# A change to a kernel

A Trainium2 kernel in Tile for eight cores. Each change is traced through the code before it is run; then its result is given, and at the end why.

## The inputs

From the reference program:

~~~python
kernel_name = 'mk_prb_d1_jaxref_r2_63489b'
~~~

The reference program's inputs, by name, type and shape, before any split over the cores:

~~~text
L0_attn_x: bfloat16 [8, 1024, 512]
L0_attn_W_in: bfloat16 [512, 2048]
L0_attn_conv_w: bfloat16 [1024, 1, 4]
L0_attn_conv_b: bfloat16 [1024]
L0_attn_W_x: bfloat16 [1024, 33]
L0_attn_A_log: bfloat16 [1024, 16]
L0_attn_D_param: bfloat16 [1024]
L0_attn_dt_bias: bfloat16 [1024]
L0_attn_W_out: bfloat16 [1024, 512]
L0_ffn_w_gate: bfloat16 [1408, 512]
L0_ffn_w_up: bfloat16 [1408, 512]
L0_ffn_w_down: bfloat16 [512, 1408]
~~~

## The kernel

This version passes the check below.

~~~python
import bisect
import numpy as np
import concourse.bass as bass
from concourse import mybir
from concourse.libnrt import (
    PhysicalAddress,
    get_dma_mask_from_physical,
    logical_to_physical_core_id,
)
dt = mybir.dt
BF, F32, I32, U16 = dt.bfloat16, dt.float32, dt.int32, dt.uint16
AF = mybir.ActivationFunctionType
ALU = mybir.AluOpType
AX = mybir.AxisListType
GROUPS = [list(range(8))]
CORES = ("core_a", "core_b", "hbm")
MAGIC = 1.5 * 2.0**22
TIE = 1.0 - 2.0**-21
def input_shard_spec():
    return {
        "L0_attn_x": (CORES, None, None),
        "L0_ffn_w_gate": (CORES, None),
        "L0_ffn_w_up": (CORES, None),
        "L0_ffn_w_down": (CORES, None),
    }
def kernel(tc, ins, outs):
    nc = tc.nc
    out = outs[0]
    T, DM, DI, NS, NI = 1024, 512, 1024, 16, 1408
    KD = DI // 128
    KM = DM // 128
    TT = T // 128
    CH = 512
    CHUNKS = [(0, 512), (512, 256), (768, 256)]
    SG = 4
    JB = 88
    x_d = ins["L0_attn_x"]
    cD = nc.dram_tensor("c_rows", [NS, T], BF)
    zD = nc.dram_tensor("z_rows", [128, KD, T], BF)
    xcD = nc.dram_tensor("xc_rows", [128, KD, T], BF)
    ident_d = nc.inline_tensor(np.eye(128, dtype=np.float32), name="ident_f32")
    v, act, pool_e, pe, sp = nc.vector, nc.scalar, nc.gpsimd, nc.tensor, nc.sync
    with (
        tc.sbuf_pool(name="const", bufs=1) as cp,
        tc.psum_pool(name="ps", bufs=1) as pp,
    ):
        def bank(tag, dtype=F32, shape=None):
            bufs = {"g": 3, "bu": 3, "y": 2}[tag]
            if shape is None:
                shape = [128, 512] if dtype == F32 else [128, 1024]
            return pp.tile(shape, dtype, tag=tag, bufs=bufs, name="ps_" + tag)
        rot = [0]
        def anybank(dtype=F32, shape=None):
            rot[0] += 1
            return bank(["bu", "y", "bu", "y", "bu"][rot[0] % 5], dtype, shape)
        ident = cp.tile([128, 128], BF, name="ident")
        pool_e.dma_start(out=ident[:], in_=ident_d[:])
        alog = cp.tile([128, KD * NS], BF, name="alog")
        Aneg = cp.tile([128, KD * NS], F32, name="Aneg")
        cb_b = cp.tile([128, KD], BF, name="cb_b")
        cbias = cp.tile([128, KD], F32, name="cbias")
        dp_b = cp.tile([128, KD], BF, name="dp_b")
        db_b = cp.tile([128, KD], BF, name="db_b")
        dbias = cp.tile([128, KD], F32, name="dbias")
        cw_b = cp.tile([128, KD, 4], BF, name="cw_b")
        wx = cp.tile([128, KD, 33], BF, name="wx")
        diagD = cp.tile([128, KD, 128], BF, name="diagD")
        state = cp.tile([128, KD * NS], F32, name="state")
        xqT = cp.tile([128, KM, T], BF, name="xqT")
        dtt = cp.tile([128, KD, T], BF, name="dtt")
        uT = cp.tile([128, TT, DI], BF, name="uT")
        uTv = uT[:].rearrange("p t (k q) -> p t k q", k=KD)
        Bt = cp.tile([128, TT, NS], F32, name="Bt")
        mine = cp.tile([128, 2112], BF, name="mine", tag="mine")
        def make_diag_b(c0, n, g):
            d = cp.tile([128, CH // 128, SG, 128], BF, name="dB", bufs=NS // SG)
            for t in range(n // 128):
                for s in range(SG):
                    scal = Bt[:, c0 // 128 + t, g * SG + s : g * SG + s + 1]
                    if c0 == 0:
                        v.tensor_scalar(d[:, t, s, :], ident[:], scal, None, ALU.mult)
                    else:
                        act.activation(d[:, t, s, :], ident[:], AF.Copy, scale=scal)
            return d
        def load_c(c0, n, g):
            b = cp.tile([128, SG, CH], BF, name="cB", bufs=NS // SG)
            sp.dma_start(out=b[:, :, 0:n], in_=cD[g * SG : g * SG + SG, c0 : c0 + n].partition_broadcast(128))
            return b
        with tc.sbuf_pool(name="front", bufs=1) as fp:
            xin = fp.tile([128, TT, DM], BF, name="xin")
            for h in range(2):
                sp.dma_start(
                    out=xin[:, 4 * h : 4 * h + 4, :],
                    in_=x_d[0, 512 * h : 512 * h + 512, :].rearrange("(a p) f -> p a f", p=128),
                )
            win_d = ins["L0_attn_W_in"].rearrange("(k p) n -> p k n", p=128)
            winx = fp.tile([128, KM, DI], BF, name="win")
            act.dma_start(out=winx[:], in_=win_d[:, :, 0:DI])
            sp.dma_start(out=cw_b[:], in_=ins["L0_attn_conv_w"].rearrange("(p k) o c -> p k (o c)", k=KD))
            sp.dma_start(out=cb_b[:], in_=ins["L0_attn_conv_b"].rearrange("(p k) -> p k", k=KD))
            sp.dma_start(out=db_b[:], in_=ins["L0_attn_dt_bias"].rearrange("(p k) -> p k", k=KD))
            sp.dma_start(out=dp_b[:], in_=ins["L0_attn_D_param"].rearrange("(p k) -> p k", k=KD))
            sp.dma_start(out=wx[:], in_=ins["L0_attn_W_x"].rearrange("(p k) s -> p k s", k=KD))
            wgu = fp.tile([88, 4, DM], BF, name="wgu")
            sp.dma_start(out=wgu[:, 0:2, :], in_=ins["L0_ffn_w_gate"].rearrange("(e p) f -> p e f", p=88))
            sp.dma_start(out=wgu[:, 2:4, :], in_=ins["L0_ffn_w_up"].rearrange("(e p) f -> p e f", p=88))
            wd = fp.tile([64, NI], BF, name="wd")
            sp.dma_start(out=wd[:], in_=ins["L0_ffn_w_down"][:, :])
            sp.dma_start(out=alog[:], in_=ins["L0_attn_A_log"].rearrange("(p k) s -> p (k s)", k=KD))
            xnT = fp.tile([128, KM, T], BF, name="xnT")
            stats = fp.tile([128, TT, 6], F32, name="stats")
            mv = fp.tile([128, TT, 2], F32, name="mv")
            rstd = fp.tile([128, TT], F32, name="rstd")
            nmr = fp.tile([128, TT], F32, name="nmr")
            xq_scale = fp.tile([128, TT, 32], F32, name="xq_scale")
            xq_rinv = fp.tile([128, TT, 32], F32, name="xq_rinv")
            eps = fp.tile([128, 1], F32, name="eps")
            v.memset(eps[:], 1e-5)
            for h in range(2):
                hs = slice(4 * h, 4 * h + 4)
                for t in range(4 * h, 4 * h + 4):
                    v.bn_stats(stats[:, t, :], xin[:, t, :])
                    v.bn_aggr(mv[:, t, :], stats[:, t, :])
                act.activation(rstd[:, hs], mv[:, hs, 1], AF.Sqrt, bias=eps[:])
                v.reciprocal(rstd[:, hs], rstd[:, hs])
                v.scalar_tensor_tensor(nmr[:, hs], mv[:, hs, 0], -1.0, rstd[:, hs], ALU.mult, ALU.mult)
                for t in range(4 * h, 4 * h + 4):
                    xnb = fp.tile([128, DM], BF, name="xnb", bufs=2)
                    act.activation(xnb[:], xin[:, t, :], AF.Identity, scale=rstd[:, t : t + 1], bias=nmr[:, t : t + 1])
                    tp = bank("g", BF, [128, KM, 128])
                    for k in range(KM):
                        pe.transpose(tp[:, k, :], xnb[:, 128 * k : 128 * k + 128], ident[:])
                    v.tensor_copy(xnT[:, :, 128 * t : 128 * t + 128], tp[:])
            v.tensor_copy(cbias[:], cb_b[:])
            v.tensor_copy(dbias[:], db_b[:])
            wxr = fp.tile([128, KD, 128], BF, name="wxr")
            v.tensor_copy(wxr[:], wx[:, :, 32:33].to_broadcast([128, KD, 128]))
            xc = fp.tile([128, KD, T], BF, name="xc")
            wxv = winx[:].rearrange("p m (q k) -> p m k q", k=KD)
            for k in range(KD):
                cwd = fp.tile([128, 4, 128], BF, name="cwd", bufs=2)
                pool_e.tensor_tensor(
                    cwd[:],
                    ident[:].unsqueeze(1).to_broadcast([128, 4, 128]),
                    cw_b[:, k].unsqueeze(2).to_broadcast([128, 4, 128]),
                    ALU.mult,
                )
                xbp = fp.tile([128, T + 4], BF, name="xbp", bufs=3)
                v.memset(xbp[:, 0:4], 0.0)
                for c in range(2):
                    ps = anybank()
                    for m in range(KM):
                        pe.matmul(ps[:], wxv[:, m, k, :], xnT[:, m, 512 * c : 512 * c + 512], start=(m == 0), stop=(m == KM - 1))
                    (act.copy if c else v.tensor_copy)(xbp[:, 4 + c * 512 : 516 + c * 512], ps[:])
                    ps2 = anybank()
                    for j in range(4):
                        pe.matmul(ps2[:], cwd[:, j, :], xbp[:, 1 + j + c * 512 : 513 + j + c * 512], start=(j == 0), stop=(j == 3))
                    act.activation(xc[:, k, 512 * c : 512 * c + 512], ps2[:], AF.Silu, bias=cbias[:, k : k + 1])
            def quant32(src, dst, nb, P, e_eng, tg, nbuf):
                s3 = src.rearrange("p (b j) -> p b j", j=16)
                t3 = lambda a: a.rearrange("p (b j) -> p b j", j=16)
                scale = fp.tile([128, 32], F32, name=tg + "q_s", bufs=2)[0:P, 0:nb]
                rinv = fp.tile([128, 32], F32, name=tg + "q_r", bufs=2)[0:P, 0:nb]
                va = fp.tile([128, 512], F32, name=tg + "q_v", bufs=nbuf)[0:P, 0 : nb * 16]
                ma = fp.tile([128, 512], F32, name=tg + "q_m", bufs=nbuf)[0:P, 0 : nb * 16]
                v.tensor_reduce(scale, s3, axis=AX.X, op=ALU.max, apply_absolute_value=True)
                v.tensor_scalar(scale, scale, 1.0 / 6.0, 1e-12, ALU.mult, ALU.max)
                v.reciprocal(rinv, scale)
                v.tensor_scalar(rinv, rinv, TIE, None, ALU.mult)
                e_eng.tensor_tensor(t3(va), s3, rinv.unsqueeze(2).to_broadcast([P, nb, 16]), ALU.mult)
                v.tensor_scalar(ma.bitcast(I32), va.bitcast(I32), 0x7F800000, None, ALU.bitwise_and)
                v.tensor_scalar(ma, ma, 1.0, MAGIC, ALU.max, ALU.mult)
                e_eng.tensor_tensor(va, va, ma, ALU.add)
                e_eng.tensor_tensor(va, va, ma, ALU.subtract)
                e_eng.tensor_tensor(dst, t3(va), scale.unsqueeze(2).to_broadcast([P, nb, 16]), ALU.mult)
            mgu = mine[:, 0:1408].rearrange("p (k m j b) -> p k m j b", k=KM, m=2, j=16)
            for m in range(2):
                wq = []
                for e in range(2):
                    wgq = fp.tile([88, DM], BF, name="wgq", bufs=2)
                    quant32(wgu[:, 2 * m + e, :], wgq[:].rearrange("p (b j) -> p b j", j=16), 32, 88, v, "w", 1)
                    wq.append(wgq)
                tp = bank("g", BF, [128, KM, 2, 88])
                for k in range(KM):
                    for e in range(2):
                        pe.transpose(tp[:, k, e, :], wq[e][:, 128 * k : 128 * k + 128], ident[0:88, 0:88])
                for k in range(KM):
                    v.tensor_copy(
                        mgu[:, k, m].rearrange("p j b -> p b j"),
                        tp[:, k].rearrange("p e q -> p (e q)").rearrange("p (b j) -> p b j", j=16),
                    )
            wdq = fp.tile([64, 16, JB], BF, name="wdq")
            for b0 in range(0, JB, 32):
                nb = min(32, JB - b0)
                quant32(wd[:, 16 * b0 : 16 * (b0 + nb)], wdq[:, :, b0 : b0 + nb].rearrange("p j b -> p b j"), nb, 64, v, "w", 1)
            wdqf = wdq[:].rearrange("p j b -> p (j b)")
            tp = bank("g", BF, [128, 11, 64])
            for q in range(11):
                pe.transpose(tp[:, q, :], wdqf[:, 128 * q : 128 * q + 128], ident[0:64, 0:64])
            v.tensor_copy(mine[:, 1408:2112].rearrange("p (q n) -> p q n", n=64), tp[:])
            for t in range(TT):
                xnf = fp.tile([128, DM], F32, name="xnf", bufs=2)
                act.activation(xnf[:], xin[:, t, :], AF.Identity, scale=rstd[:, t : t + 1], bias=nmr[:, t : t + 1])
                xq = fp.tile([128, DM], BF, name="xq", bufs=2)
                quant32(xnf[:], xq[:].rearrange("p (b j) -> p b j", j=16), 32, 128, pool_e, "x", 2)
                tp = bank("g", BF, [128, KM, 128])
                for k in range(KM):
                    pe.transpose(tp[:, k, :], xq[:, 128 * k : 128 * k + 128], ident[:])
                act.copy(xqT[:, :, 128 * t : 128 * t + 128], tp[:])
            ps_dt = []
            for c in range(2):
                cs = slice(c * 512, c * 512 + 512)
                ps = bank("y")
                ps_dt.append(ps)
                for k in range(KD):
                    pe.matmul(ps[:], wxr[:, k, :], xc[:, k, cs], start=(k == 0), stop=(k == KD - 1))
                psb = bank("bu")
                for t in range(4):
                    for k in range(KD):
                        pe.matmul(psb[:, NS * t : NS * t + NS], xc[:, k, 512 * c + 128 * t : 512 * c + 128 * t + 128], wx[:, k, 0:NS], start=(k == 0), stop=(k == KD - 1))
                v.tensor_copy(Bt[:, 4 * c : 4 * c + 4, :], psb[:, 0 : 4 * NS].rearrange("p (t s) -> p t s", s=NS))
                psc = bank("bu")
                for k in range(KD):
                    pe.matmul(psc[0:NS, :], wx[:, k, NS : 2 * NS], xc[:, k, cs], start=(k == 0), stop=(k == KD - 1))
                crow = fp.tile([NS, 512], BF, name="crow", bufs=2)
                v.tensor_copy(crow[:], psc[0:NS, :])
                sp.dma_start(out=cD[:, cs], in_=crow[:])
                if c == 0:
                    dB0 = [make_diag_b(0, CHUNKS[0][1], g) for g in range(NS // SG)]
            sp.dma_start(out=xcD[:, :, :], in_=xc[:])
            winz = fp.tile([128, KM, DI], BF, name="win")
            sp.dma_start(out=winz[:], in_=win_d[:, :, DI:])
            wzv = winz[:].rearrange("p m (q k) -> p m k q", k=KD)
            for c in range(2):
                cs = slice(c * 512, c * 512 + 512)
                for h in range(2):
                    zt = fp.tile([128, 4, 512], BF, name="zs", bufs=2)
                    for k in range(4 * h, 4 * h + 4):
                        ps = bank("bu")
                        for m in range(KM):
                            pe.matmul(ps[:], wzv[:, m, k, :], xnT[:, m, cs], start=(m == 0), stop=(m == KM - 1))
                        act.activation(zt[:, k - 4 * h, :], ps[:], AF.Silu)
                    sp.dma_start(out=zD[:, 4 * h : 4 * h + 4, cs], in_=zt[:])
            for c in range(2):
                cs = slice(c * 512, c * 512 + 512)
                for k in range(KD):
                    act.activation(dtt[:, k, cs], ps_dt[c][:], AF.Softplus, bias=dbias[:, k : k + 1])
                for k in range(KD):
                    u = fp.tile([128, 512], BF, name="u", bufs=2)
                    v.tensor_tensor(u[:], dtt[:, k, cs], xc[:, k, cs], ALU.mult)
                    tp = bank("bu", BF, [128, 4, 128])
                    for t in range(4):
                        pe.transpose(tp[:, t, :], u[:, 128 * t : 128 * t + 128], ident[:])
                    v.tensor_copy(uTv[:, c * 4 : c * 4 + 4, k, :], tp[:])
            act.activation(Aneg[:], alog[:], AF.Exp)
            v.tensor_scalar(Aneg[:], Aneg[:], -1.0, None, ALU.mult)
            pool_e.tensor_tensor(
                diagD[:],
                ident[:].unsqueeze(1).to_broadcast([128, KD, 128]),
                dp_b[:].unsqueeze(2).to_broadcast([128, KD, 128]),
                ALU.mult,
            )
        with tc.sbuf_pool(name="main", bufs=1, reuse_waits="tile") as mp:
            every = mp.tile([128, 8, 2112], BF, name="every", tag="big")
            wout = mp.tile([128, KD, DM], BF, name="wout")
            sp.dma_start(out=wout[:], in_=ins["L0_attn_W_out"].rearrange("(p k) n -> p k n", k=KD))
            with tc.collective(replica_groups=GROUPS, shared_outs=[every[:]], sems=1) as cc:
                cc.remote_dma_broadcast_einops(every[:], mine[:], remote_sem=cc.sems[0], repeat="R p f -> S p R f")
                cc.wait_inc(cc.sems[0], 16, acquire=[every[:]])
            ev_gu = every[:, :, 0:1408].rearrange("p r (k m j b) -> p k m j r b", k=KM, m=2, j=16)
            ev_d = every[:, :, 1408:2112].rearrange("p r (q n) -> p q r n", n=64)
            ffnx = mp.tile([128, TT, DM], F32, name="ffnx")
            NG = NS // SG
            slots = [(ci, k, g, si) for ci in range(len(CHUNKS)) for k in range(KD) for g in range(NG) for si in range(SG)]
            PER = KD * NS
            SLOT_US = {512: 1.5, 256: 0.62, 128: 0.34}
            stime = [0.0]
            for ci, _, _, _ in slots:
                stime.append(stime[-1] + SLOT_US[CHUNKS[ci][1]])
            events = {}
            def at(slot, fn):
                events.setdefault(max(slot, 0), []).append(fn)
            def at_us(t, fn):
                at(min(bisect.bisect_left(stime, t), len(slots) + 40), fn)
            dBs = {(0, g): dB0[g] for g in range(NG)}
            cBs, dAs, bus, hhs, yps, xts, zts, ygs, obs = {}, {}, {}, {}, {}, {}, {}, {}, {}
            ffn_t = {}
            def ctx(ci):
                c0, n = CHUNKS[ci]
                return c0, n, slice(c0, c0 + n), n // 128, c0 // 128
            def do_exp(j):
                ci, k, g, si = slots[j]
                c0, n, cs, nt, T0 = ctx(ci)
                col = k * NS + g * SG + si
                dA = cp.tile([128, CH], BF, name="dA", bufs=8)
                act.activation(dA[:, 0:n], dtt[:, k, cs], AF.Exp, scale=Aneg[:, col : col + 1])
                dAs[j] = dA
            def do_bu(j):
                ci, k, g, si = slots[j]
                c0, n, cs, nt, T0 = ctx(ci)
                bu = bank("bu")
                for t in range(nt):
                    pe.matmul(bu[:, 128 * t : 128 * t + 128], uTv[:, T0 + t, k, :], dBs[ci, g][:, t, si, :], start=True, stop=True)
                bus[j] = bu
            def do_scan(j):
                ci, k, g, si = slots[j]
                c0, n, cs, nt, T0 = ctx(ci)
                col = k * NS + g * SG + si
                if si == 0:
                    hhs[j // SG] = cp.tile([128, SG, CH], BF, name="hh", bufs=4)
                v.tensor_tensor_scan(
                    hhs[j // SG][:, si, 0:n], dAs.pop(j)[:, 0:n], bus.pop(j)[:, 0:n],
                    0.0 if ci == 0 else state[:, col : col + 1], ALU.mult, ALU.add,
                )
            def do_hc(G):
                ci, k, g, _ = slots[G * SG]
                c0, n, cs, nt, T0 = ctx(ci)
                hh = hhs[G]
                if ci + 1 < len(CHUNKS):
                    pool_e.tensor_copy(state[:, k * NS + g * SG : k * NS + g * SG + SG], hh[:, :, n - 1])
                final = G >= len(slots) // SG - 2
                (v if final else pool_e).tensor_tensor(hh[:, :, 0:n], hh[:, :, 0:n], cBs[ci, g][:, :, 0:n], ALU.mult)
            def do_yacc(G, si):
                ci, k, g, _ = slots[G * SG]
                c0, n, cs, nt, T0 = ctx(ci)
                if g == 0 and si == 0:
                    yps[ci, k] = bank("y")
                    pe.matmul(yps[ci, k][:, 0:n], diagD[:, k, :], xts.pop((ci, k))[:, 0:n], start=True, stop=False)
                pe.matmul(yps[ci, k][:, 0:n], ident[:], hhs[G][:, si, 0:n], start=False, stop=(g == NG - 1 and si == SG - 1))
                if si == SG - 1:
                    hhs.pop(G)
            def do_yg(ci, k):
                c0, n, cs, nt, T0 = ctx(ci)
                if k == 0:
                    ygs[ci] = mp.tile([128, KD, n], BF, name=f"yg{n}", bufs=1)
                v.tensor_tensor(ygs[ci][:, k, 0:n], yps.pop((ci, k))[:, 0:n], zts.pop((ci, k))[:, 0:n], ALU.mult)
            def do_loads(ci, k):
                c0, n, cs, nt, T0 = ctx(ci)
                zts[ci, k] = cp.tile([128, CH], BF, name="ztl", bufs=2)
                sp.dma_start(out=zts[ci, k][:, 0:n], in_=zD[:, k, cs])
                xts[ci, k] = cp.tile([128, CH], BF, name="xtl", bufs=2)
                sp.dma_start(out=xts[ci, k][:, 0:n], in_=xcD[:, k, cs])
            def ffn_mm(t, u):
                jg, m = u // 2, u % 2
                if u == 0:
                    ffn_t[t] = {
                        "h0": mp.tile([128, NI], BF, name="hg", bufs=2),
                        "h1": mp.tile([128, NI], BF, name="hu", bufs=2),
                    }
                ps = bank("g")
                for k in range(KM):
                    pe.matmul(ps[:, 0:352], xqT[:, k, 128 * t : 128 * t + 128], ev_gu[:, k, m, 4 * jg : 4 * jg + 4], start=(k == 0), stop=(k == KM - 1))
                ffn_t[t]["ps", u] = ps
            def ffn_ev(t, u):
                jg, m = u // 2, u % 2
                act.copy(ffn_t[t][f"h{m}"][:, 352 * jg : 352 * jg + 352], ffn_t[t].pop(("ps", u))[:, 0:352])
            def ffn_silu(t):
                act.activation(ffn_t[t]["h0"][:], ffn_t[t]["h0"][:], AF.Silu)
            def ffn_q1(t):
                d = ffn_t[t]
                hb = d["hb"] = mp.tile([128, NI], BF, name="hb", bufs=1)
                v.tensor_tensor(hb[:], d["h0"][:], d["h1"][:], ALU.mult)
            def ffn_q2(t):
                d = ffn_t[t]
                ha = d["ha"] = mp.tile([128, NI], BF, name="hm", bufs=1)
                m1 = d["m1"] = mp.tile([128, 704], BF, name="m1", bufs=1)
                v.tensor_scalar(ha[:].bitcast(U16), d["hb"][:].bitcast(U16), 0x7FFF, None, ALU.bitwise_and)
                v.tensor_tensor(m1[:], ha[:, 0:704], ha[:, 704:], ALU.max)
            def ffn_q3(t):
                d = ffn_t[t]
                m1 = d["m1"]
                m2 = mp.tile([128, 352], BF, name="m2", bufs=1)
                v.tensor_tensor(m2[:], m1[:, 0:352], m1[:, 352:], ALU.max)
                v.tensor_tensor(m1[:, 0:176], m2[:, 0:176], m2[:, 176:], ALU.max)
                v.tensor_tensor(m2[:, 0:88], m1[:, 0:88], m1[:, 88:176], ALU.max)
                sc = d["sc"] = mp.tile([128, 2, JB], F32, name="sc", bufs=1)
                v.tensor_scalar(sc[:, 0], m2[:, 0:88], 1.0 / 6.0, 1e-12, ALU.mult, ALU.max)
            def ffn_q4(t):
                d = ffn_t[t]
                scb = d["scb"] = mp.tile([128, 2, JB], BF, name="scb", bufs=2)
                v.reciprocal(d["sc"][:, 1], d["sc"][:, 0])
                v.tensor_copy(scb[:], d["sc"][:])
            j3 = lambda a: a.rearrange("p (j b) -> p j b", b=JB)
            def ffn_q5(t):
                d = ffn_t[t]
                hv = d["hv"] = mp.tile([128, NI], BF, name="hv", bufs=2)
                v.tensor_tensor(j3(hv[:]), j3(d["hb"][:]), d["scb"][:, 1].unsqueeze(1).to_broadcast([128, 16, JB]), ALU.mult)
            def ffn_q6(t):
                d = ffn_t[t]
                hm = d["hm"] = mp.tile([128, NI], BF, name="hm", bufs=1)
                v.tensor_scalar(hm[:].bitcast(U16), d["hv"][:].bitcast(U16), 0x7F80, None, ALU.bitwise_and)
                v.tensor_scalar(hm[:], hm[:], 1.0, 96.0, ALU.max, ALU.mult)
            def ffn_q7(t, op):
                d = ffn_t[t]
                pool_e.tensor_tensor(d["hv"][:], d["hv"][:], d["hm"][:], op)
            def ffn_q8(t):
                d = ffn_t[t]
                v.tensor_tensor(j3(d["hv"][:]), j3(d["hv"][:]), d["scb"][:, 0].unsqueeze(1).to_broadcast([128, 16, JB]), ALU.mult)
            def ffn_tr(t, h):
                d = ffn_t[t]
                if h == 0:
                    d["hT"] = mp.tile([128, 11, 128], BF, name="hT", bufs=1)
                    d["xr"] = mp.tile([128, DM], BF, name="xr", bufs=1)
                    sp.dma_start(out=d["xr"][:], in_=x_d[0, 128 * t : 128 * t + 128, :])
                q0, q1 = ((0, 6), (6, 11))[h]
                tp = d["tp", h] = bank("g", BF, [128, 6, 128])
                for q in range(q0, q1):
                    pe.transpose(tp[:, q - q0, :], d["hv"][:, 128 * q : 128 * q + 128], ident[:])
            def ffn_trc(t, h):
                d = ffn_t[t]
                q0, q1 = ((0, 6), (6, 11))[h]
                act.copy(d["hT"][:, q0:q1, :], d.pop(("tp", h))[:, 0 : q1 - q0, :])
            def ffn_dn(t, i):
                d = ffn_t[t]
                if i == 0:
                    d["po"] = bank("g")
                for q in range(4 * i, min(4 * i + 4, 11)):
                    pe.matmul(d["po"][:], d["hT"][:, q, :], ev_d[:, q], start=(q == 0), stop=False)
                if i == 2:
                    pe.matmul(d["po"][:], ident[:], d["xr"][:], start=False, stop=True)
            def ffn_out(t):
                act.copy(ffnx[:, t, :], ffn_t.pop(t)["po"][:])
            def wo_mm(ci, t, k0, k1):
                po = obs.get((ci, t))
                if po is None:
                    po = obs[ci, t] = bank("g")
                for k in range(k0, k1):
                    pe.matmul(po[:], ygs[ci][:, k, 128 * t : 128 * t + 128], wout[:, k, :], start=(k == 0), stop=(k == KD - 1))
            def wo_add(ci, t):
                c0, n, cs, nt, T0 = ctx(ci)
                if t == 0:
                    obs[ci] = cp.tile([128, CH // 128, DM], BF, name="ob", tag="mine")
                v.tensor_tensor(obs[ci][:, t, :], obs.pop((ci, t))[:], ffnx[:, T0 + t, :], ALU.add)
            def deliver(ci):
                c0, n, cs, nt, T0 = ctx(ci)
                ob = obs[ci]
                gath = mp.tile([128, 8, CH // 128, DM], BF, name="gath", tag="big")
                with tc.collective(replica_groups=GROUPS, shared_outs=[gath[:]], sems=1, stream=f"out{ci}") as cc:
                    for arm in tc.SwitchCoreId([mybir.EngineType.Pool], n=128):
                        r = arm.logical % 8
                        root = logical_to_physical_core_id(arm.logical - r, arm.node_id_4)
                        rpa = PhysicalAddress.from_phys(root, node_id=arm.node_id_4)
                        if r:
                            cc.remote_dma(
                                gath[:, r, 0:nt], ob[:, 0:nt], remote_sem=cc.sems[0], pid=rpa.pnc, routing_id=rpa.rid,
                                dma_engine_mask=get_dma_mask_from_physical(int(arm) % 128, root),
                            )
                        else:
                            cc.wait_entry_barrier(synchronizes=[gath[:]])
                            m = 0
                            for q in range(1, 8):
                                qp = logical_to_physical_core_id(arm.logical + q, arm.node_id_4)
                                m += bin(get_dma_mask_from_physical(qp, root)).count("1")
                            cc.wait_inc(cc.sems[0], m, acquire=[gath[:]])
                pid = nc.sync.partition_id()
                o_v = out[:, cs, :].rearrange("r (t p) f -> r p t f", p=128)
                sp.dma_start(out=o_v[0], in_=ob[:, 0:nt])
                for r in range(1, 8):
                    sp.dma_start(out=o_v[r], in_=gath[:, r, 0:nt], cond=(pid < 1))
            NSL = len(slots)
            LEXP, LBU = 6, 2
            for j, (ci, k, g, si) in enumerate(slots):
                G = j // SG
                if si == 0 and g == 0:
                    at(j - 10, lambda ci=ci, k=k: do_loads(ci, k))
                if k == 0 and si == 0:
                    if ci:
                        def mk(ci=ci, g=g):
                            c0, n = CHUNKS[ci]
                            dBs[ci, g] = make_diag_b(c0, n, g)
                        at(j - 16 + SG - LBU + 1, mk)
                    at(j - 16 + 8 if ci else 0, lambda ci=ci, g=g: cBs.__setitem__((ci, g), load_c(CHUNKS[ci][0], CHUNKS[ci][1], g)))
                if si == SG - 1:
                    at(j + 1, lambda G=G: do_hc(G))
                    for i in range(SG):
                        at(j + SG + 2 + i, lambda G=G, i=i: do_yacc(G, i))
                    if g == NG - 1:
                        at(j + 2 * SG + 3, lambda ci=ci, k=k: do_yg(ci, k))
            t0 = 12.0
            for t in range(TT):
                b = t0 + 23.5 * t
                for u in range(8):
                    at_us(b + 2.9 * u, lambda t=t, u=u: ffn_mm(t, u))
                    at_us(b + 2.9 * u + 2.5, lambda t=t, u=u: ffn_ev(t, u))
                at_us(b + 24.5, lambda t=t: ffn_silu(t))
                for i, f in enumerate((ffn_q1, ffn_q2, ffn_q3, ffn_q4, ffn_q5, ffn_q6)):
                    at_us(b + 30 + 1.5 * i, lambda t=t, f=f: f(t))
                at_us(b + 40, lambda t=t: ffn_q7(t, ALU.add))
                at_us(b + 46, lambda t=t: ffn_q7(t, ALU.subtract))
                at_us(b + 54, lambda t=t: ffn_q8(t))
                for h in range(2):
                    at_us(b + 57 + 1.5 * h, lambda t=t, h=h: ffn_tr(t, h))
                    at_us(b + 59 + 1.5 * h, lambda t=t, h=h: ffn_trc(t, h))
                for i in range(3):
                    at_us(b + 63 + 1.5 * i, lambda t=t, i=i: ffn_dn(t, i))
                at_us(b + 69, lambda t=t: ffn_out(t))
            for ci, (c0, n) in enumerate(CHUNKS):
                nt = n // 128
                if ci + 1 < len(CHUNKS):
                    sp_ = {512: 3, 256: 2}[n]
                    j0 = (ci + 1) * PER + 2 * SG + 4
                    for t in range(nt):
                        for h in range(2):
                            at(j0 + sp_ * (2 * t + h), lambda ci=ci, t=t, h=h: wo_mm(ci, t, 4 * h, 4 * h + 4))
                        at(j0 + sp_ * (2 * t + 3), lambda ci=ci, t=t: wo_add(ci, t))
                    j1 = j0 + sp_ * (2 * nt + 3)
                    if ci == 0:
                        at_us(max(stime[j1], t0 + 23.5 * 7 + 73), lambda ci=ci: deliver(ci))
                    else:
                        at(j1, lambda ci=ci: deliver(ci))
                else:
                    for k in range(KD):
                        jj = ci * PER + 16 * k + 15 + 2 * SG + 4
                        for t in range(nt):
                            at(jj, lambda ci=ci, t=t, k=k: wo_mm(ci, t, k, k + 1))
                    for t in range(nt):
                        at(NSL + 40 + t, lambda ci=ci, t=t: wo_add(ci, t))
                    at(NSL + 50, lambda ci=ci: deliver(ci))
            ET = mybir.EngineType
            with tc.manual_schedule(engines={ET.PE, ET.Activation, ET.DVE, ET.Pool}):
                for j in range(LEXP):
                    do_exp(j)
                for j in range(LBU):
                    do_bu(j)
                for j in range(max(NSL, max(events) + 1)):
                    if j + LEXP < NSL:
                        do_exp(j + LEXP)
                    if j + LBU < NSL:
                        do_bu(j + LBU)
                    if j < NSL:
                        do_scan(j)
                    for fn in events.pop(j, ()):
                        fn()
~~~

## The check

Each version is built for the chip and then run in the instruction-level simulator with its race detector on. The run must end, and the outputs must be finite and agree with the reference within bounds. A version can fail by a data race, a semaphore race, a deadlock, NaN or inf, wrong values, a read of memory that it has not written, or a refusal by the build. The simulator fills memory that was never written with NaN and refuses most reads of bytes that still belong to an earlier tile. Tile gives a tile its slot at its first write; tiles of one tag take their slots in the order in which the code first writes them, while other ready work may be reordered; a deadlock over slots is found when the kernel is built. The race detector takes semaphore waits and drains, with what follows from them, as order. Queue order serves between TensorE's matmuls and transposes, except in the row-tile case below; on another engine it does not order a compute instruction's write after an earlier compute instruction's read, whatever the distance. It also counts as data races, when nothing orders them, two engines on one PSUM bank and 32-partition quadrant, reads included; two matmuls from different row tiles of one tiling mode into one bank and quadrant; and two Pool instructions in which different Q7 cores both read or both write the same 16 partitions, the cores being counted from each operand's start partition. A wait on an engine's compute instruction covers its earlier compute instructions. Most reads of SBUF or PSUM bytes last written under another tensor's name are refused, padding included.

## Change 1, to the kernel above

~~~diff
--- before.py
+++ after.py
@@ -75,9 +75,17 @@
         def make_diag_b(c0, n, g):
             d = cp.tile([128, CH // 128, SG, 128], BF, name="dB", bufs=NS // SG)
             for t in range(n // 128):
+                if c0 == 0 and g >= 2:
+                    pool_e.tensor_tensor(
+                        d[:, t],
+                        ident[:].unsqueeze(1).to_broadcast([128, SG, 128]),
+                        Bt[:, t, g * SG : g * SG + SG].unsqueeze(2).to_broadcast([128, SG, 128]),
+                        ALU.mult,
+                    )
+                    continue
                 for s in range(SG):
                     scal = Bt[:, c0 // 128 + t, g * SG + s : g * SG + s + 1]
-                    if c0 == 0:
+                    if c0 == 0 and g < 2:
                         v.tensor_scalar(d[:, t, s, :], ident[:], scal, None, ALU.mult)
                     else:
                         act.activation(d[:, t, s, :], ident[:], AF.Copy, scale=scal)
@@ -88,10 +96,10 @@
             return b
         with tc.sbuf_pool(name="front", bufs=1) as fp:
             xin = fp.tile([128, TT, DM], BF, name="xin")
-            for h in range(2):
+            for h in range(4):
                 sp.dma_start(
-                    out=xin[:, 4 * h : 4 * h + 4, :],
-                    in_=x_d[0, 512 * h : 512 * h + 512, :].rearrange("(a p) f -> p a f", p=128),
+                    out=xin[:, 2 * h : 2 * h + 2, :],
+                    in_=x_d[0, 256 * h : 256 * h + 256, :].rearrange("(a p) f -> p a f", p=128),
                 )
             win_d = ins["L0_attn_W_in"].rearrange("(k p) n -> p k n", p=128)
             winx = fp.tile([128, KM, DI], BF, name="win")
@@ -116,15 +124,15 @@
             xq_rinv = fp.tile([128, TT, 32], F32, name="xq_rinv")
             eps = fp.tile([128, 1], F32, name="eps")
             v.memset(eps[:], 1e-5)
-            for h in range(2):
-                hs = slice(4 * h, 4 * h + 4)
-                for t in range(4 * h, 4 * h + 4):
+            for h in range(4):
+                hs = slice(2 * h, 2 * h + 2)
+                for t in range(2 * h, 2 * h + 2):
                     v.bn_stats(stats[:, t, :], xin[:, t, :])
                     v.bn_aggr(mv[:, t, :], stats[:, t, :])
                 act.activation(rstd[:, hs], mv[:, hs, 1], AF.Sqrt, bias=eps[:])
                 v.reciprocal(rstd[:, hs], rstd[:, hs])
                 v.scalar_tensor_tensor(nmr[:, hs], mv[:, hs, 0], -1.0, rstd[:, hs], ALU.mult, ALU.mult)
-                for t in range(4 * h, 4 * h + 4):
+                for t in range(2 * h, 2 * h + 2):
                     xnb = fp.tile([128, DM], BF, name="xnb", bufs=2)
                     act.activation(xnb[:], xin[:, t, :], AF.Identity, scale=rstd[:, t : t + 1], bias=nmr[:, t : t + 1])
                     tp = bank("g", BF, [128, KM, 128])
@@ -192,7 +200,7 @@
             wdq = fp.tile([64, 16, JB], BF, name="wdq")
             for b0 in range(0, JB, 32):
                 nb = min(32, JB - b0)
-                quant32(wd[:, 16 * b0 : 16 * (b0 + nb)], wdq[:, :, b0 : b0 + nb].rearrange("p j b -> p b j"), nb, 64, v, "w", 1)
+                quant32(wd[:, 16 * b0 : 16 * (b0 + nb)], wdq[:, :, b0 : b0 + nb].rearrange("p j b -> p b j"), nb, 64, pool_e, "x", 2)
             wdqf = wdq[:].rearrange("p j b -> p (j b)")
             tp = bank("g", BF, [128, 11, 64])
             for q in range(11):
@@ -207,6 +215,8 @@
                 for k in range(KM):
                     pe.transpose(tp[:, k, :], xq[:, 128 * k : 128 * k + 128], ident[:])
                 act.copy(xqT[:, :, 128 * t : 128 * t + 128], tp[:])
+            winz = fp.tile([128, KM, DI], BF, name="win")
+            act.dma_start(out=winz[:], in_=win_d[:, :, DI:])
             ps_dt = []
             for c in range(2):
                 cs = slice(c * 512, c * 512 + 512)
@@ -227,20 +237,17 @@
                 sp.dma_start(out=cD[:, cs], in_=crow[:])
                 if c == 0:
                     dB0 = [make_diag_b(0, CHUNKS[0][1], g) for g in range(NS // SG)]
-            sp.dma_start(out=xcD[:, :, :], in_=xc[:])
-            winz = fp.tile([128, KM, DI], BF, name="win")
-            sp.dma_start(out=winz[:], in_=win_d[:, :, DI:])
             wzv = winz[:].rearrange("p m (q k) -> p m k q", k=KD)
+            zs = fp.tile([128, KD, 512], BF, name="zs", bufs=1)
+            for k in range(KD):
+                ps = bank("bu")
+                for m in range(KM):
+                    pe.matmul(ps[:], wzv[:, m, k, :], xnT[:, m, 0:512], start=(m == 0), stop=(m == KM - 1))
+                act.activation(zs[:, k, :], ps[:], AF.Silu)
+                if k % 4 == 3:
+                    sp.dma_start(out=zD[:, k - 3 : k + 1, 0:512], in_=zs[:, k - 3 : k + 1, :])
             for c in range(2):
-                cs = slice(c * 512, c * 512 + 512)
-                for h in range(2):
-                    zt = fp.tile([128, 4, 512], BF, name="zs", bufs=2)
-                    for k in range(4 * h, 4 * h + 4):
-                        ps = bank("bu")
-                        for m in range(KM):
-                            pe.matmul(ps[:], wzv[:, m, k, :], xnT[:, m, cs], start=(m == 0), stop=(m == KM - 1))
-                        act.activation(zt[:, k - 4 * h, :], ps[:], AF.Silu)
-                    sp.dma_start(out=zD[:, 4 * h : 4 * h + 4, cs], in_=zt[:])
+                sp.dma_start(out=xcD[:, :, 512 * c : 512 * c + 512], in_=xc[:, :, 512 * c : 512 * c + 512])
             for c in range(2):
                 cs = slice(c * 512, c * 512 + 512)
                 for k in range(KD):
@@ -260,16 +267,8 @@
                 dp_b[:].unsqueeze(2).to_broadcast([128, KD, 128]),
                 ALU.mult,
             )
-        with tc.sbuf_pool(name="main", bufs=1, reuse_waits="tile") as mp:
-            every = mp.tile([128, 8, 2112], BF, name="every", tag="big")
-            wout = mp.tile([128, KD, DM], BF, name="wout")
-            sp.dma_start(out=wout[:], in_=ins["L0_attn_W_out"].rearrange("(p k) n -> p k n", k=KD))
-            with tc.collective(replica_groups=GROUPS, shared_outs=[every[:]], sems=1) as cc:
-                cc.remote_dma_broadcast_einops(every[:], mine[:], remote_sem=cc.sems[0], repeat="R p f -> S p R f")
-                cc.wait_inc(cc.sems[0], 16, acquire=[every[:]])
-            ev_gu = every[:, :, 0:1408].rearrange("p r (k m j b) -> p k m j r b", k=KM, m=2, j=16)
-            ev_d = every[:, :, 1408:2112].rearrange("p r (q n) -> p q r n", n=64)
-            ffnx = mp.tile([128, TT, DM], F32, name="ffnx")
+            ET = mybir.EngineType
+            pools = [None]
             NG = NS // SG
             slots = [(ci, k, g, si) for ci in range(len(CHUNKS)) for k in range(KD) for g in range(NG) for si in range(SG)]
             PER = KD * NS
@@ -332,7 +331,7 @@
             def do_yg(ci, k):
                 c0, n, cs, nt, T0 = ctx(ci)
                 if k == 0:
-                    ygs[ci] = mp.tile([128, KD, n], BF, name=f"yg{n}", bufs=1)
+                    ygs[ci] = pools[0].tile([128, KD, n], BF, name=f"yg{n}", bufs=1)
                 v.tensor_tensor(ygs[ci][:, k, 0:n], yps.pop((ci, k))[:, 0:n], zts.pop((ci, k))[:, 0:n], ALU.mult)
             def do_loads(ci, k):
                 c0, n, cs, nt, T0 = ctx(ci)
@@ -476,7 +475,7 @@
                         at(j + SG + 2 + i, lambda G=G, i=i: do_yacc(G, i))
                     if g == NG - 1:
                         at(j + 2 * SG + 3, lambda ci=ci, k=k: do_yg(ci, k))
-            t0 = 12.0
+            t0 = 48.0
             for t in range(TT):
                 b = t0 + 23.5 * t
                 for u in range(8):
@@ -516,18 +515,51 @@
                     for t in range(nt):
                         at(NSL + 40 + t, lambda ci=ci, t=t: wo_add(ci, t))
                     at(NSL + 50, lambda ci=ci: deliver(ci))
-            ET = mybir.EngineType
-            with tc.manual_schedule(engines={ET.PE, ET.Activation, ET.DVE, ET.Pool}):
-                for j in range(LEXP):
-                    do_exp(j)
-                for j in range(LBU):
-                    do_bu(j)
-                for j in range(max(NSL, max(events) + 1)):
-                    if j + LEXP < NSL:
-                        do_exp(j + LEXP)
-                    if j + LBU < NSL:
-                        do_bu(j + LBU)
-                    if j < NSL:
-                        do_scan(j)
-                    for fn in events.pop(j, ()):
-                        fn()
+            def z_mm(k):
+                ps = zps[k] = bank("g")
+                for m in range(KM):
+                    pe.matmul(ps[:], wzv[:, m, k, :], xnT[:, m, 512:1024], start=(m == 0), stop=(m == KM - 1))
+            def z_ev(k):
+                if k == 0:
+                    zps["t"] = fp.tile([128, KD, 512], BF, name="zs", bufs=1)
+                act.copy(zps["t"][:, k, :], zps.pop(k)[:])
+            def z_silu(h):
+                hs = slice(4 * h, 4 * h + 4)
+                act.activation(zps["t"][:, hs, :], zps["t"][:, hs, :], AF.Silu)
+                sp.dma_start(out=zD[:, hs, 512:1024], in_=zps["t"][:, hs, :])
+            zps = {}
+            for k in range(KD):
+                at(2 * k + 1, lambda k=k: z_mm(k))
+                at(2 * k + 3, lambda k=k: z_ev(k))
+            for h in range(2):
+                at(8 * h + 10, lambda h=h: z_silu(h))
+            def run(j0, j1):
+                with tc.manual_schedule(engines={ET.PE, ET.Activation, ET.DVE, ET.Pool}):
+                    if j0 == 0:
+                        for j in range(LEXP):
+                            do_exp(j)
+                        for j in range(LBU):
+                            do_bu(j)
+                    for j in range(j0, j1):
+                        if j + LEXP < NSL:
+                            do_exp(j + LEXP)
+                        if j + LBU < NSL:
+                            do_bu(j + LBU)
+                        if j < NSL:
+                            do_scan(j)
+                        for fn in events.pop(j, ()):
+                            fn()
+            PH1 = 25
+            run(0, PH1)
+        with tc.sbuf_pool(name="main", bufs=1, reuse_waits="tile") as mp:
+            pools[0] = mp
+            every = mp.tile([128, 8, 2112], BF, name="every", tag="big")
+            wout = mp.tile([128, KD, DM], BF, name="wout")
+            sp.dma_start(out=wout[:], in_=ins["L0_attn_W_out"].rearrange("(p k) n -> p k n", k=KD))
+            with tc.collective(replica_groups=GROUPS, shared_outs=[every[:]], sems=1) as cc:
+                cc.remote_dma_broadcast_einops(every[:], mine[:], remote_sem=cc.sems[0], repeat="R p f -> S p R f")
+                cc.wait_inc(cc.sems[0], 16, acquire=[every[:]])
+            ev_gu = every[:, :, 0:1408].rearrange("p r (k m j b) -> p k m j r b", k=KM, m=2, j=16)
+            ev_d = every[:, :, 1408:2112].rearrange("p r (q n) -> p q r n", n=64)
+            ffnx = mp.tile([128, TT, DM], F32, name="ffnx")
+            run(PH1, max(NSL, max(events) + 1))
~~~

### Trace

1. Hunks, in order.
 - `make_diag_b`: for chunk 0, `g >= 2` is built by one `pool_e.tensor_tensor` per t, and `g < 2` stays on Vector.
 - `xin` load and LayerNorm statistics: four pieces of two t, instead of two pieces of four.
 - `wd` quantization: Pool in place of Vector, tags `xq_*` with two buffers.
 - `winz`: load moves ahead of the dt matmuls and onto the `act` queue, same tag `win`.
 - z rows: columns 0:512 are made up front into `zs` (tag `zs`, `bufs=1`); columns 512:1024 become events `z_mm`, `z_ev`, `z_silu` in `g` banks. The `xcD` store is split in two.
 - `t0`: 12.0 becomes 48.0.
 - Schedule: `run(0, 25)` executes inside the `front` pool; `main`, the broadcast and `run(25, ...)` follow.

2. Pool diagonals. Output `d[:, t]` is [128,4,128]; the inputs are `ident` and `Bt[:, t, 4g:4g+4]`, both broadcast, all in SBUF and all starting at partition 0. With c0 = 0, t runs 0..3, and `v.tensor_copy(Bt[:, 4 * c : 4 * c + 4, :], ...)` at c = 0 wrote exactly those rows beforehand. Pool touches no PSUM here. All sixteen [128,128] blocks of each g are written, since `continue` skips only the per-s loop. Legal and initialised.

3. Statistics. h = 0 covers t 0,1; h = 3 covers t 6,7. DMA piece h writes rows 2h, 2h+1, and the halves read match. Nothing is left unwritten.

4. `wd` on Pool. nb is 32, 32, 24, so at most 512 columns of `xq_v` are used, on partitions 0:64. Each operand starts at partition 0, so core k keeps the same partitions throughout. `scale`, `rinv`, `va` and `ma` are each written before they are read. Closed.

5. `winz` on tag `win`, one slot. The slot frees after the conv loop's last `wxv` matmul, all earlier in the code. Its readers, `wzv` matmuls, come later. No cycle.

6. `zs`. The old tag was 2 × 4096 bytes, the new one 1 × 8192, so the pool does not grow. The second `zs` tile is first written by `z_ev(0)` at slot 3; the first tile's readers are the two zD stores, already emitted and independent of the loop. `z_ev(3)` is at slot 9 and `z_silu(0)` at 10; `z_ev(7)` at 17 and `z_silu(1)` at 18. At slot 2k+3, `z_ev(k)` is registered before `z_mm(k+1)`, so at most two `g` banks are live out of three. All are below slot 25. Chunk 1 reads zD from slot 118 onward. Closed.

7. Does phase 1 touch anything from `main`? The first `do_yg` is at 15 + 8 + 3 = 26, and `pools[0]` is set before `run(25, ...)`. The first `ffn_mm` is at 48/1.5 = slot 32. `z_mm` needs `fp` tiles only to slot 15. The k = 2 load at slot 22 needs the `ztl` slot that `do_yg(0,0)` frees at 26, across the split; the load is on `sp`, which the manual schedule does not list, and no phase 1 instruction consumes it. How the builder treats the boundary between two manual blocks is not in the printed lines, so nothing is rested on it.

8. `t0 = 48.0`: which events move? Every `at_us` event shifts by 36 us, while the `at` events keep their slots. `stime[128] = 128 * 1.5 = 192`, then 0.62 per slot. Is `ffnx` still written before `wo_add` reads it?
 - `ffn_out(3)` is at 48 + 70.5 + 69 = 187.5 us, before slot 128. `wo_add(0,3)` is at 140 + 27 = 167. In order.
 - `ffn_out(5)` is at 48 + 117.5 + 69 = 234.5 us, slot 197; `wo_add(1,1)` is at 278. In order.
 - `ffn_out(7)` is at 281.5 us, slot 273; chunk 2 adds are at 424 and later. In order.

9. `deliver(0)`: `at_us(max(stime[j1], t0 + 23.5 * 7 + 73), ...)`. For ci = 0, j0 = 140 and j1 = 140 + 3 × 11 = 173, `stime` = 192 + 45 × 0.62 = 219.9. The other term was 12 + 164.5 + 73 = 249.5 and is now 285.5. The first m with 192 + 0.62m ≥ 285.5 is 151, so `deliver(0)` moves from slot 221 to slot 279. Tag `big`: the last reader of `every` is `ffn_dn(7,2)` at 278.5 us, slot 268, which precedes it.

10. Is the other buffer of `deliver(0)`, `obs[0]`, still held when something else needs it? `wo_add` with t = 0 runs `obs[ci] = cp.tile([128, CH // 128, DM], BF, name="ob", tag="mine")`. The pool `cp` has `bufs=1`, so `mine`, `obs[0]`, `obs[1]` and `obs[2]` share one slot. For ci = 1: j0 = 2 × 128 + 8 + 4 = 268, sp_ = 2, so `wo_add(1,0)` is at 268 + 6 = 274 and `wo_add(1,1)` at 278. `deliver(1)` is at 268 + 2 × 7 = 282.
 So `obs[1]` is first written at slot 274, five slots before `deliver(0)` at 279 emits the readers of `obs[0]`. With t0 = 12 the delivery was at 221, well before 274.

11. Can the readers of `obs[0]` go ahead of the blocked write? `wo_add(1,0)` is a Vector instruction in the manual schedule, which lists DVE and Pool. It waits for the slot of `obs[0]`, whose release needs `cc.remote_dma(gath[:, r, 0:nt], ob[:, 0:nt], ...)` inside a Pool `SwitchCoreId` and the `sp` store of `ob`. Vector order then has `do_scan(275)` behind the blocked add. `do_hc(68)` at slot 276 is a Pool `tensor_tensor` reading `hh` from scans 272 to 275. In Pool's order it stands before the remote send of slot 279. The chain is therefore: add at 274 waits for the send; the send waits behind `do_hc(68)`; that waits for scan 275; that waits behind the add. It is a cycle whatever the timing, and it is over a slot, so the build would find it.

12. Other readings of step 10: `obs[0]` remains in the dictionary, since `obs.pop((ci, t))` removes only the tuple keys; no Python error comes first. Chunk 2's `obs[2]` is at 424, after 282, harmless.

13. Weighing. The front hunks close on their lines, and the boundary of step 7 is only unseen. The delay of `t0` carries `deliver(0)` past the first write of the next tile in the single `mine` slot, which no schedule allowed by the manual order can satisfy. The forecast is a deadlock over the tag `mine`, found when the kernel is built.

Verdict before the run: it deadlocks (chance of passing: 4 in 100).

### Result

The version deadlocked.

~~~text
concourse.bass_interp.DeadlockException: Deadlock detected!
Tile xtl_5225 (needed by I-5226, InstDMACopy from kernel.py::341) is waiting for a slot of tag 'xtl' (without tag= or offset=, a tile's tag is its name) of pool 'const' (bufs=2); all of that tag's slots are held by xtl_4613, xtl_4774.
Tile ztl_4772 (needed by I-4773, InstDMACopy from kernel.py::339) is waiting for a slot of tag 'ztl' (without tag= or offset=, a tile's tag is its name) of pool 'const' (bufs=2); all of that tag's slots are held by ztl_4427, ztl_4611.
Tile ob_4736 (needed by I-4737, InstTensorTensor from kernel.py::432) is waiting for a slot of tag 'mine' of pool 'const' (bufs=1); all of that tag's slots are held by ob_3411.
Tile dA_4758 (needed by I-4759, InstActivation from kernel.py::295) is waiting for a slot of tag 'dA' (without tag= or offset=, a tile's tag is its name) of pool 'const' (bufs=8); all of that tag's slots are held by dA_4682, dA_4689, dA_4700, dA_4707, dA_4721, dA_4729, dA_4742, dA_4749.
Tile ps_bu_4751 (needed by I-4752, InstMatmult from kernel.py::302) is waiting for a slot of tag 'bu' of pool 'ps' (bufs=3); all of that tag's slots are held by ps_bu_4723, ps_bu_4731, ps_bu_4744.
If the tiles on a line above must be live at the same time, raise bufs= for their tag or give some of them another tag.
Core 0, ins I-4747, InstTensorScalarPtr from kernel.py::310 deadlocked waiting for instruction I-4737, InstTensorTensor from kernel.py::432 to start in instruction I-4747
Core 0, ins I-4753, InstMatmult from kernel.py::302 deadlocked waiting for instruction I-4752, InstMatmult from kernel.py::302 to start in instruction I-4753
Core 0, ins I-4755, InstTensorScalarPtr from kernel.py::310 deadlocked waiting for instruction I-4747, InstTensorScalarPtr from kernel.py::310 to start in instruction I-4755
Core 0, ins I-4756, InstMatmult from kernel.py::328 deadlocked waiting for instruction I-4753, InstMatmult from kernel.py::302 to start in instruction I-4756
[cut]
~~~

## Trying a fix

Steps 10 and 11 found this fault. `ob_4736`, needed by I-4737 on DVE, is `obs[1]` of `wo_add(1,0)`; `ob_3411`, holding the one slot of `mine`, is `obs[0]`. Likely the other waits follow from it. The send must precede slot 274, and behind `ffn_dn(7,2)` at 268 it is safe for tag `big`.

~~~diff
--- before.py
+++ after.py
@@ -505,5 +505,5 @@
                     j1 = j0 + sp_ * (2 * nt + 3)
                     if ci == 0:
-                        at_us(max(stime[j1], t0 + 23.5 * 7 + 73), lambda ci=ci: deliver(ci))
+                        at_us(max(stime[j1], t0 + 23.5 * 7 + 67), lambda ci=ci: deliver(ci))
                     else:
                         at(j1, lambda ci=ci: deliver(ci))
~~~

The time becomes 279.5 us, and 87.5 / 0.62 rounds up to 142, so `deliver(0)` stands at slot 270. That is two slots after the last reader of `every` and four before `obs[1]` is written. The loads of slot 262 are freed by `do_yg` at 266, so the `sp` store is not held. In `g`, `po` of t = 7 and the two chunk 1 banks make three. What remains is a race or wrong value in the front part, which the build stopped short of showing. Chance of passing: 82 in 100.

The patched version passed the check.

The run confirms that sending at slot 270 removes the cycle, with every hunk of the change kept; the patched version was not run on a chip. It cures the fault, adds no order beyond need, and gives up 6 us of `deliver(0)`'s margin behind the last reader of `every`. "The send must precede slot 274" is too strict: at slot 274 `deliver(0)` is registered before chunk 1's add. The constant 67 remains tied to `t0`, and no hunk was tested alone.

## Why change 1 failed

The pool `const` gives the tag `mine` one slot, and every chunk's `ob` takes it when `wo_add` runs with `t == 0`. The rule is that the readers of the old tile must be able to finish without anything that stands behind the new tile's first write.

With `t0 = 12.0`, `deliver(0)` stood at slot 221, well ahead of the add at 274, so the fixed slots of the adds were safe although no line tied them to `t0`. With `t0 = 48.0` it stood at slot 279, behind that add and behind `do_hc(68)`, which needs a scan that stands behind the add.

On a chip. The build stops while the instructions are being ordered, so no program exists and nothing reaches a chip.

The trace in hindsight. Step 10 decided it, by setting slot 274 against slot 279; step 11 closed the cycle through Pool's order. The Pool half, through `do_hc(68)`, is not in the printed part of the message and rests on the code's order. Step 9 had the last reader of `every` at slot 268, which left room for an earlier delivery. Step 7 left the boundary between the two manual blocks open. The patched version keeps `run(0, PH1)`, the front hunks and `t0 = 48.0`, so in the simulator these doubts are settled. No second fault showed.

To carry over. When a time constant moves scheduled events while others stay at fixed slots, recompute for each tag, whatever its number of slots, which tile's slot each first write takes over. If a reader of that old tile is now emitted after the write, check that it can still finish without anything that stands behind the write. The load of slot 22 in step 7 is emitted before the `do_yg` of slot 26 that frees its slot, and the patched version passes with it.
